# Closing subspace-rotation stage: residuals held in SBUF and an unrolled software pipeline over the eight samples

A Trainium2 kernel in raw Bass, reviewed for correctness before it was run.

## The reference

~~~python
import numpy as np
import jax
import jax.numpy as jnp
def _softmax(x, axis=-1):
    return jax.nn.softmax(x, axis=axis)
def _gelu(x):
    return jax.nn.gelu(x, approximate=True)
def _silu(x):
    return jax.nn.silu(x)
def _sigmoid(x):
    return jax.nn.sigmoid(x)
def _layernorm(x, axis=-1, eps=1e-05):
    m = jnp.mean(x, axis=axis, keepdims=True)
    v = jnp.var(x, axis=axis, keepdims=True)
    return (x - m) / jnp.sqrt(v + eps)
def _scatter_add(tgt, idx, src, axis=0):
    return tgt.at[idx].add(src)
def _segment_sum(src, seg, n):
    return jax.ops.segment_sum(src, seg, n)
kernel_name = 'mk_cond_seq_d2_seqx_r4_137086'
def setup_inputs(seed: int=0):
    np.random.seed(seed)
    _w = jnp.asarray
    def _rec_inputs():
        import jax
        import jax.numpy as jnp
        _rk = jax.random.key(seed)
        x = 1.648e-05 + 1 * jax.random.normal(jax.random.fold_in(_rk, 1), (8, 256, 288), jnp.float32)
        _lenS = 256 - jax.random.randint(jax.random.fold_in(_rk, 7), (8,), 0, max(1, 256 // 4) + 1, jnp.int32)
        _lenS2 = 256 - jax.random.randint(jax.random.fold_in(_rk, 8), (8,), 0, max(1, 256 // 4) + 1, jnp.int32)
        cond_1152 = 0.00914911 + 1.00357 * jax.random.normal(jax.random.fold_in(_rk, 11), (8, 288), jnp.float32)
        return (x, cond_1152)
    x, cond_1152 = _rec_inputs()
    def _L0_cond_setup():
        import jax, jax.numpy as jnp
        import numpy as np
        B, N, D = (8, 256, 288)
        H = 16
        HD = D // H
        HID = 4 * D
        EPS = 1e-06
        def _ln(x):
            mu = jnp.mean(x, axis=-1, keepdims=True)
            var = jnp.mean(jnp.square(x - mu), axis=-1, keepdims=True)
            return (x - mu) * jax.lax.rsqrt(var + EPS)
        def _modulate(x, shift, scale):
            return x * (1.0 + scale[:, None, :]) + shift[:, None, :]
        def _attn(x, w_qkv, b_qkv, w_proj, b_proj):
            b, n, d = x.shape
            qkv = (x @ w_qkv + b_qkv).reshape(b, n, 3, H, HD)
            q = qkv[:, :, 0].transpose(0, 2, 1, 3)
            k = qkv[:, :, 1].transpose(0, 2, 1, 3)
            v = qkv[:, :, 2].transpose(0, 2, 1, 3)
            scores = jnp.einsum('bhnd,bhmd->bhnm', q, k) * HD ** (-0.5)
            attn = jax.nn.softmax(scores, axis=-1)
            out = jnp.einsum('bhnm,bhmd->bhnd', attn, v)
            out = out.transpose(0, 2, 1, 3).reshape(b, n, d)
            return out @ w_proj + b_proj
        key = jax.random.key(seed)
        ks = jax.random.split(key, 12)
        s = 0.02
        return {'x': jax.random.normal(ks[0], (B, N, D), jnp.float32), 't_emb': jax.random.normal(ks[1], (B, D), jnp.float32), 'w_qkv': jax.random.normal(ks[2], (D, 3 * D), jnp.float32) * s, 'b_qkv': jax.random.normal(ks[3], (3 * D,), jnp.float32) * s, 'w_proj': jax.random.normal(ks[4], (D, D), jnp.float32) * s, 'b_proj': jax.random.normal(ks[5], (D,), jnp.float32) * s, 'w_fc1': jax.random.normal(ks[6], (D, HID), jnp.float32) * s, 'b_fc1': jax.random.normal(ks[7], (HID,), jnp.float32) * s, 'w_fc2': jax.random.normal(ks[8], (HID, D), jnp.float32) * s, 'b_fc2': jax.random.normal(ks[9], (D,), jnp.float32) * s, 'w_ada': jax.random.normal(ks[10], (D, 6 * D), jnp.float32) * s, 'b_ada': jax.random.normal(ks[11], (6 * D,), jnp.float32) * s}
    _L0_cond_all = _L0_cond_setup()
    _L0_cond_in = {k: v for k, v in _L0_cond_all.items() if k in ('w_qkv', 'b_qkv', 'w_proj', 'b_proj', 'w_fc1', 'b_fc1', 'w_fc2', 'b_fc2', 'w_ada', 'b_ada')}
    del _L0_cond_all
    def _L1_cond_setup():
        import jax, jax.numpy as jnp
        import numpy as np
        from jax.scipy.linalg import expm
        N, D, COND_DIM = (288, 64, 288)
        B, T = (16, 256)
        def _rotation(cond, W, b):
            v = jax.nn.silu(cond) @ W.T + b
            iu, ju = jnp.triu_indices(D, k=1)
            A = jnp.zeros((cond.shape[0], D, D), dtype=v.dtype)
            A = A.at[:, iu, ju].set(v).at[:, ju, iu].set(-v)
            return expm(A)
        key = jax.random.key(seed)
        k1, k2, k3, k4, k5 = jax.random.split(key, 5)
        x = jax.random.normal(k1, (B, T, N), dtype=jnp.float32)
        cond = jax.random.normal(k2, (B, COND_DIM), dtype=jnp.float32)
        P = jax.random.normal(k3, (N, D), dtype=jnp.float32)
        n_skew = D * (D - 1) // 2
        bound = 1.0 / np.sqrt(COND_DIM)
        W = jax.random.uniform(k4, (n_skew, COND_DIM), minval=-bound, maxval=bound, dtype=jnp.float32)
        b = jax.random.uniform(k5, (n_skew,), minval=-bound, maxval=bound, dtype=jnp.float32)
        return {'x': x, 'cond': cond, 'P': P, 'W': W, 'b': b}
    _L1_cond_all = _L1_cond_setup()
    _L1_cond_in = {k: v for k, v in _L1_cond_all.items() if k in ('P', 'W', 'b')}
    del _L1_cond_all
    return {'x': x, 'cond_1152': cond_1152, 'L0_cond_w_qkv': _L0_cond_in['w_qkv'], 'L0_cond_b_qkv': _L0_cond_in['b_qkv'], 'L0_cond_w_proj': _L0_cond_in['w_proj'], 'L0_cond_b_proj': _L0_cond_in['b_proj'], 'L0_cond_w_fc1': _L0_cond_in['w_fc1'], 'L0_cond_b_fc1': _L0_cond_in['b_fc1'], 'L0_cond_w_fc2': _L0_cond_in['w_fc2'], 'L0_cond_b_fc2': _L0_cond_in['b_fc2'], 'L0_cond_w_ada': _L0_cond_in['w_ada'], 'L0_cond_b_ada': _L0_cond_in['b_ada'], 'L1_cond_P': _L1_cond_in['P'], 'L1_cond_W': _L1_cond_in['W'], 'L1_cond_b': _L1_cond_in['b']}
def reference(x, cond_1152, L0_cond_w_qkv, L0_cond_b_qkv, L0_cond_w_proj, L0_cond_b_proj, L0_cond_w_fc1, L0_cond_b_fc1, L0_cond_w_fc2, L0_cond_b_fc2, L0_cond_w_ada, L0_cond_b_ada, L1_cond_P, L1_cond_W, L1_cond_b):
    import jax
    import jax.numpy as jnp
    def _L0_cond_ref(x, t_emb, w_qkv, b_qkv, w_proj, b_proj, w_fc1, b_fc1, w_fc2, b_fc2, w_ada, b_ada):
        import jax, jax.numpy as jnp
        import numpy as np
        B, N, D = (8, 256, 288)
        H = 16
        HD = D // H
        HID = 4 * D
        EPS = 1e-06
        def _ln(x):
            mu = jnp.mean(x, axis=-1, keepdims=True)
            var = jnp.mean(jnp.square(x - mu), axis=-1, keepdims=True)
            return (x - mu) * jax.lax.rsqrt(var + EPS)
        def _modulate(x, shift, scale):
            return x * (1.0 + scale[:, None, :]) + shift[:, None, :]
        def _attn(x, w_qkv, b_qkv, w_proj, b_proj):
            b, n, d = x.shape
            qkv = (x @ w_qkv + b_qkv).reshape(b, n, 3, H, HD)
            q = qkv[:, :, 0].transpose(0, 2, 1, 3)
            k = qkv[:, :, 1].transpose(0, 2, 1, 3)
            v = qkv[:, :, 2].transpose(0, 2, 1, 3)
            scores = jnp.einsum('bhnd,bhmd->bhnm', q, k) * HD ** (-0.5)
            attn = jax.nn.softmax(scores, axis=-1)
            out = jnp.einsum('bhnm,bhmd->bhnd', attn, v)
            out = out.transpose(0, 2, 1, 3).reshape(b, n, d)
            return out @ w_proj + b_proj
        ada = jax.nn.silu(t_emb) @ w_ada + b_ada
        shift_a, scale_a, gate_a, shift_f, scale_f, gate_f = jnp.split(ada, 6, axis=-1)
        x = x + gate_a[:, None, :] * _attn(_modulate(_ln(x), shift_a, scale_a), w_qkv, b_qkv, w_proj, b_proj)
        h = _modulate(_ln(x), shift_f, scale_f)
        h = jax.nn.gelu(h @ w_fc1 + b_fc1, approximate=True) @ w_fc2 + b_fc2
        return x + gate_f[:, None, :] * h
    def _L1_cond_ref(x, cond, P, W, b):
        import jax, jax.numpy as jnp
        import numpy as np
        from jax.scipy.linalg import expm
        N, D, COND_DIM = (288, 64, 288)
        B, T = (16, 256)
        def _rotation(cond, W, b):
            v = jax.nn.silu(cond) @ W.T + b
            iu, ju = jnp.triu_indices(D, k=1)
            A = jnp.zeros((cond.shape[0], D, D), dtype=v.dtype)
            A = A.at[:, iu, ju].set(v).at[:, ju, iu].set(-v)
            return expm(A)
        U, _ = jnp.linalg.qr(P)
        R = _rotation(cond, W, b)
        z = jnp.einsum('btn,nd->btd', x, U)
        z_rot = jnp.einsum('btd,bde->bte', z, R)
        x_rot = x + jnp.einsum('btd,nd->btn', z_rot - z, U)
        return x_rot
    x = _L0_cond_ref(x, cond_1152, L0_cond_w_qkv, L0_cond_b_qkv, L0_cond_w_proj, L0_cond_b_proj, L0_cond_w_fc1, L0_cond_b_fc1, L0_cond_w_fc2, L0_cond_b_fc2, L0_cond_w_ada, L0_cond_b_ada)
    x = _L1_cond_ref(x, cond_1152, L1_cond_P, L1_cond_W, L1_cond_b)
    return x
_drawn_inputs = setup_inputs
def setup_inputs(seed=0):
    import zlib
    import numpy as np
    out = dict(_drawn_inputs(seed))
    spreads = {}
    factors = {'L0_cond_w_qkv': 8.0,
     'L0_cond_b_qkv': 8.0,
     'L0_cond_w_proj': 8.0,
     'L0_cond_b_proj': 21.529,
     'L0_cond_b_fc1': 60.79,
     'L0_cond_b_fc2': 22.026,
     'L0_cond_b_ada': 8.0,
     'L0_cond_w_fc1': 3.304,
     'L0_cond_w_fc2': 2.947}
    for name, (base, spread) in spreads.items():
        noise = np.random.default_rng([zlib.crc32(name.encode()), seed]).standard_normal(out[name].shape)
        drawn = base * np.exp(spread * noise) if base else spread * noise
        out[name] = jnp.asarray(drawn.astype(out[name].dtype))
    for name, factor in factors.items():
        out[name] = (out[name] * factor).astype(out[name].dtype)
    return out
~~~

## The kernel before

This version passed the check below.

Parts that the change does not touch are left out, as marked.

~~~python
from contextlib import ExitStack
import numpy as np
import concourse.bass as bass
from concourse import mybir
B, N, D = 8, 256, 288
H = 16
HD = D // H
HID = 4 * D
R = 64
P128 = 128
KB, KP = 3, 96
NT = N // P128
FT = HID // P128
HG, GH = 4, 4
HEADS = [6, 5, 5]
STACK = 4 * HD
TAYLOR = 10
PER_SAMPLE_SQ = 3
SQUARINGS = (B - 1) * PER_SAMPLE_SQ
QR_STEPS = R // B
LN_EPS = 1e-6
KIND = {"shift_a": 0, "scale_a": 1, "gate_a": 2, "shift_f": 3, "scale_f": 4, "gate_f": 5}
MOD = ["shift_a", "scale_a", "shift_f", "scale_f"]
WCHUNK = 4
CHUNKS = R // WCHUNK
Q4 = B // 2
def at_least(engine, semaphore, value):
    if isinstance(value, int) and value <= 0:
        return
# ... lines 30 to 33 left out
def build(nc, t):
    f32, f32r, i32 = mybir.dt.float32, mybir.dt.float32r, mybir.dt.int32
    ALU, ACT, AX = mybir.AluOpType, mybir.ActivationFunctionType, mybir.AxisListType
    ctx, setup_ctx = ExitStack(), ExitStack()
    with ctx:
        def sb(name, shape, dt=f32, where=ctx):
            return where.enter_context(nc.sbuf_tensor(name, shape, dt))
        def sem(name):
            return ctx.enter_context(nc.semaphore(name))
# ... lines 43 to 64 left out
        X_flat = X[:].rearrange("p q j -> p (q j)")
        norm1, scl = sb("norm1", [P128, Q4]), sb("scl", [P128, Q4])
        fi = sb("fi", [P128, SQUARINGS, Q4], i32)
        flags = keep[:].bitcast(f32).rearrange("p q r -> p (q r)")[:, 0:Q4 * SQUARINGS]\
            .rearrange("p (q k) -> p q k", q=Q4)
        rowmask = sb("rowmask", [KP, KB, R + 1])
        Pm = sb("Pm", [KP, KB, R + 1])
        Uh = sb("Uh", [KP, KB, R])
        pivot = sb("pivot", [KP, KB + 1])
        sr = sb("sr", [KP, 2 * R])
        small = sb("small", [KP, 12])
        wrow = sb("wrow", [KP, R])
        gates = sb("gates", [B, 2 * D])
        wada = sb("wada", [KP, KB, 6 * D], f32, setup_ctx)
        raw_qkv = sb("raw_qkv", [KP, KB, 3 * D], f32, setup_ctx)
        raw_fc1 = sb("raw_fc1", [KP, KB, HID], f32, setup_ctx)
        raw_fc2 = sb("raw_fc2", [P128, FT, D], f32, setup_ctx)
        setup_ctx.close()
        q_st = sb("q_st", [STACK + 2, H, N], f32r)
        k_st = sb("k_st", [STACK + 2, H, N], f32r)
        probs = sb("probs", [P128, 4, 2, NT, N])
        v_aug = sb("v_aug", [P128, NT, H, 32])
        o_nrm = sb("o_nrm", [P128, HG, N])
        skew_ctx = ExitStack()
        wskew = sb("wskew", [KP, 3, KB, WCHUNK, R], f32, skew_ctx)
        skew_ctx.close()
        NG = 3
        g32 = sb("g32", [P128, NG, N])
        g_hi, g_lo = sb("g_hi", [P128, NG, N], f32r), sb("g_lo", [P128, NG, N], f32r)
        xa = sb("xa", [P128, NT, D])
        xb = sb("xb", [P128, NT, D])
        xn = sb("xn", [P128, NT, D])
        stats = sb("stats", [P128, NT, 6])
        mv = sb("mv", [P128, 2, NT, 2])
        rstd = sb("rstd", [P128, 2, NT])
        h32 = sb("h32", [KP, KB, N])
        h1_hi, h1_lo = sb("h1_hi", [KP, KB, N], f32r), sb("h1_lo", [KP, KB, N], f32r)
        h2_hi, h2_lo = sb("h2_hi", [KP, KB, N], f32r), sb("h2_lo", [KP, KB, N], f32r)
        NS = 6
        qk_hi, qk_lo = sb("qk_hi", [6 * HD, NS, N], f32r), sb("qk_lo", [6 * HD, NS, N], f32r)
        o_raw = sb("o_raw", [P128, 2, N])
        o_inv = sb("o_inv", [P128, 2, NT, GH])
        rowmax = sb("rowmax", [P128, NT, H])
        nm_hi, nm_lo = sb("nm_hi", [H, N], f32r), sb("nm_lo", [H, N], f32r)
        gate_bc = sb("gate_bc", [P128, 2 * D])
        gb2 = sb("gb2", [P128, D])
        gated = sb("gated", [P128, 2, D])
        rot_out = probs[0:R, 0:3, :, :, :].rearrange("p a b c n -> p (a b c n)")[:, 0:B * D]\
            .rearrange("p (b d) -> p b d", b=B)
        late = probs[:, 3, :, :, :].rearrange("p b c n -> p (b c n)")
        U_q = late[0:KP, 0:KB * R].rearrange("p (a j) -> p a j", a=KB)
        QT = late[:, KB * R:KB * R + D]
        UhT = late[0:R, 512:512 + D]
        Gm, L, LT, ET, UT1, Xq = (o_nrm[0:R].rearrange("p g n -> p (g n)")[:, k * R:(k + 1) * R] for k in range(6))
        dcol = small[0:R, 10:12]
        x3T = (h32[:], g32[0:KP])
        z_sb = (gated[0:R, 0, 0:N], gated[0:R, 1, 0:N])
        x_fin = (xa, xb)
        bank = ctx.enter_context(nc.psum_tensor("bank", [P128, 8, 512], f32))
        gate_dram = nc.dram_tensor("gate_scratch", (B, 2 * D), f32).ap()
        x3_dram = nc.dram_tensor("x3_scratch", (B, P128, NT, D), f32).ap()
        names = """consts ident_in wada_in wada_rest cond_in bias_in p_in qkv_in fc1_in fc2_in
        silu ada_pe gates_pe ada_out gates_out gates_stored hi_qkv hi_fc1 hi_fc2 lo_qkv split_out adab_pe adab_out ones_set ones_in pool_set
        link setup_done skew_pe skew_sum perm_pe skew_out exp_pe exp_out exp_small keep_out passed passed_pe passed_pool
        pivot_out dots_pe sr_out root_out qr_link refl_out fac_pe fac_out
        xa_in xb_in x3_stored gate_in
        stat1 stat2 mv1 mv2 eps1 eps2 rstd1 rstd2 xn1 xn2 t1_pe t2_pe h32_1 h32_2 hhi1 hhi2 h1_out h2_out
        qk_pe qk_hi_out qk_lo_out v_pe v_out max_pe max_out maxt_pe nmhi_out nm_out nm_in
        st_pe prob_out pv_pe o_out sums_pe inv_out bc_pe nrm_out proj_pe gated1 x2_out
        gb2_out x2b_out fc1_pe gelu_out ghi_out glo_out fc2k_pe gated2 x3_out
        fin_in0 fin_in1 t3_pe x3t_out x3t_rest z_pe z_out rot_pe y_out y_stored"""
        S = {n: sem(n) for n in names.split()}
        stack_in = [sem(f"stack_in{i}") for i in range(6)]
        wskew_in = [sem(f"wskew_in{i}") for i in range(3)]
        N_CONSTS = 7
        EXP_ROUNDS = TAYLOR + 2
        block = ctx.enter_context(nc.Block())
        @block.sync
        def _(sp):
            def load(dst, src, s):
                sp.dma_start(dst, src).then_inc(s, 16)
            load(scond[:], t["condT"], S["cond_in"])
            load(wada[:, :, 0:2 * D], t["w_ada"][:, :, 0:2 * D], S["wada_in"])
            load(bada[:], t["b_ada"], S["wada_in"])
            load(xa[:], t["x"][0], S["xa_in"])
            load(ident[:], t["ident"], S["ident_in"])
            load(raw_qkv[:], t["w_qkv"], S["qkv_in"])
            load(wada[:, :, 2 * D:6 * D], t["w_ada"][:, :, 2 * D:6 * D], S["wada_rest"])
            load(gates[:], t["b_gate"], S["wada_rest"])
            load(raw_fc1[:], t["w_fc1"], S["fc1_in"])
            load(bqk[:], t["b_qk"], S["bias_in"])
            load(raw_fc2[:], t["w_fc2"], S["fc2_in"])
            load(Pm[:], t["P"], S["consts"])
            load(rowmask[:], t["rowmask"], S["consts"])
            def skew_load(c):
                if c >= 3:
                    sp.wait_ge(S["skew_pe"], c - 2)
                load(wskew[:, c % 3], t["w_skew"][:, :, c * WCHUNK:(c + 1) * WCHUNK, :], wskew_in[c % 3])
            for c in range(3):
                skew_load(c)
            load(sel[:], t["sel"], S["consts"])
            load(thr[:], t["thr"], S["consts"])
            load(bskew[:], t["b_skew"], S["consts"])
            load(eye2[:], t["eye2"], S["consts"])
            load(striu[:], t["striu"], S["consts"])
            load(bv[:], t["b_v"].partition_broadcast(P128), S["bias_in"])
            load(bfc1[:], t["b_fc1"], S["bias_in"])
            load(bfc2[:], t["b_fc2"].partition_broadcast(P128), S["bias_in"])
            load(wproj[:], t["w_proj"], S["bias_in"])
            load(xb[:], t["x"][0], S["xb_in"])
            for c in range(3, CHUNKS):
                skew_load(c)
            sp.wait_ge(S["gates_out"], 1)
            load(gate_dram, gates[:], S["gates_stored"])
            sp.wait_ge(S["gates_stored"], 16)
            load(gate_bc[:], gate_dram[0, :].partition_broadcast(P128), S["gate_in"])
            sp.wait_ge(S["ones_set"], 1)
            sp.wait_ge(S["setup_done"], 1)
            load(k_st[STACK:STACK + 2, :, :].bitcast(f32), ones_r[:].bitcast(f32).unsqueeze(1).to_broadcast([2, H, N]),
                 S["ones_in"])
            def stack(n):
                at_least(sp, S["st_pe"], n * 8)
                for i in range(6):
                    h0, nh = sum(HEADS[:i // 2]), HEADS[i // 2]
                    dst = (q_st, k_st)[i % 2]
                    for low in range(2):
                        sp.wait_ge(S["qk_lo_out" if low else "qk_hi_out"], n * 6 + i + 1)
                        src = (qk_hi, qk_lo)[low]
                        for r in ((2 * low, 2 * low + 1) if i % 2 == 0 else (low, low + 2)):
                            sp.dma_start(dst[r * HD:(r + 1) * HD, h0:h0 + nh, :].bitcast(f32),
                                         src[0:nh * HD, i, :].bitcast(f32)).then_inc(stack_in[i], 16)
            def negmax(n):
                sp.wait_ge(S["nm_out"], n + 1)
                sp.dma_start(q_st[STACK:STACK + 1, :, :].bitcast(f32), nm_hi[:].bitcast(f32)).then_inc(S["nm_in"], 16)
                sp.dma_start(q_st[STACK + 1:STACK + 2, :, :].bitcast(f32), nm_lo[:].bitcast(f32)).then_inc(S["nm_in"], 16)
            def next_xa(n):
                sp.wait_ge(S["xn1"], n * NT)
                sp.dma_start(xa[:], t["x"][n]).then_inc(S["xa_in"], 16)
            def x3_to_scratch(n):
                sp.wait_ge(S["x3_out"], (n + 1) * NT)
                sp.dma_start(x3_dram[n], xb[:]).then_inc(S["x3_stored"], 16)
            def next_xb(n):
                sp.dma_start(gate_bc[:], gate_dram[bass.ds(n, 1), :].rearrange("o d -> (o d)")
                             .partition_broadcast(P128)).then_inc(S["gate_in"], 16)
                sp.wait_ge(S["x3_stored"], n * 16)
                sp.dma_start(xb[:], t["x"][n]).then_inc(S["xb_in"], 16)
            stack(0)
            next_xa(1)
            negmax(0)
            def step(i, last_attention):
                stack(i + 1)
                if not last_attention:
                    next_xa(i + 2)
                negmax(i + 1)
                x3_to_scratch(i)
                next_xb(i + 1)
            with sp.Fori(0, B - 2) as i:
                step(i, False)
            step(B - 2, True)
            x3_to_scratch(B - 1)
            sp.wait_ge(S["x3_stored"], B * 16)
            def finish_load(n, u):
                at_least(sp, S["y_stored"], (n - 1) * 16)
                sp.dma_start(x_fin[u][:], x3_dram[n]).then_inc(S[f"fin_in{u}"], 16)
            def finish_store(n, u):
                sp.wait_ge(S["y_out"], (n + 1) * NT)
                sp.dma_start(t["y"][n], x_fin[u][:]).then_inc(S["y_stored"], 16)
            finish_load(0, 0)
            finish_load(1, 1)
            with sp.Fori(0, B // 2 - 1) as i:
                for u in range(2):
                    finish_store(2 * i + u, u)
                    sp.wait_ge(S["y_stored"], (2 * i + u + 1) * 16)
                    sp.dma_start(x_fin[u][:], x3_dram[2 * i + (u + 2)]).then_inc(S[f"fin_in{u}"], 16)
            finish_store(B - 2, 0)
            finish_store(B - 1, 1)
            sp.wait_ge(S["y_stored"], 16 * B)
        @block.tensor
        def _(pe):
            def mm(out, lhsT, rhs, start, stop):
                return pe.matmul(out, lhsT, rhs, start=start, stop=stop)
            def mm3(out, lhsT, rhs, start, stop):
                mm(out, lhsT[0], rhs[0], start, False)
                mm(out, lhsT[0], rhs[1], False, False)
                return mm(out, lhsT[1], rhs[0], False, stop)
            def ada(m0, done):
                for m in range(m0, m0 + 2):
                    for fb in range(KB):
                        c = KIND[MOD[m]] * D + fb * KP
                        o = (m * KB + fb) * B
                        for kb in range(KB):
                            last = mm(bank[0:KP, 2 + m0 // 2, o:o + B], wada[:, kb, c:c + KP], scond[:, kb, :],
                                      kb == 0, kb == KB - 1)
                last.then_inc(S[done], 1)
            def gate_rows():
                for g, name in enumerate(("gate_a", "gate_f")):
                    for kb in range(KB):
                        last = mm(bank[0:B, 4 + g, 0:D], scond[:, kb, :],
                                  wada[:, kb, KIND[name] * D:(KIND[name] + 1) * D], kb == 0, kb == KB - 1)
                last.then_inc(S["gates_pe"], 1)
            def halves(out, lhsT, rhs):
                for f in range(2):
                    last = mm(out(slice(f * R, (f + 1) * R)), lhsT(slice(f * R, (f + 1) * R)),
                              rhs(slice(f * R, (f + 1) * R)), True, True)
                return last
            def skew(c):
                pe.wait_ge(wskew_in[c % 3], 16 * (c // 3 + 1))
                for jj in range(0, WCHUNK, 2):
                    for kb in range(KB):
                        pair = (c * WCHUNK + jj) // 2
                        last = mm(bank[:, 6, pair:B * R // 2:R // 2],
                                  wskew[:, c % 3, kb, jj:jj + 2, :].rearrange("p j i -> p (j i)"), scond[:, kb, :],
                                  kb == 0, kb == KB - 1)
                last.then_inc(S["skew_pe"], 1)
            def skew_place():
                pe.wait_ge(S["skew_sum"], 1)
                for odd in range(2):
                    for f in range(2):
                        half = slice(odd * R, (odd + 1) * R)
                        last = mm(bank[f * R:(f + 1) * R, 7 - odd, 0:Q4 * R // 2], ident[half, half],
                                  X_flat[half, f * Q4 * R // 2:(f + 1) * Q4 * R // 2], True, True)
                last.then_inc(S["perm_pe"], 1)
            def per_sample(bk, o, lhsT, rhs):
# ... lines 288 to 314 left out
            def qr(n, k, bk, o):
# ... lines 316 to 319 left out
                mm(bank[0:KP, bk, o + R:o + 2 * R], pivot[:, KB:KB + 1].to_broadcast([KP, KP]), Pm[:, 0, 0:R],
                   True, True).then_inc(S["dots_pe"], 1)
            def factor(k):
                pe.wait_ge(S["fac_out"], k + 1)
# ... lines 324 to 343 left out
                else:
                    for q in range(Q4):
                        b = (k - 10) * Q4 + q
                        p = slice(b // Q4 * R, (b // Q4 + 1) * R)
                        last = mm(bank[0:R, 4 + q, 0:D], XT[p, q, :], QT[p, :], True, True)
                last.then_inc(S["fac_pe"], 1)
            def transpose_rows(bk, src, done):
# ... lines 351 to 356 left out
            def t1(n):
                pe.wait_ge(S["xn1"], (n + 1) * NT)
                transpose_rows(0, xn, S["t1_pe"])
            def qk(n, i):
                if i == 0:
# ... lines 362 to 378 left out
            def max_scores(n, h):
# ... lines 380 to 385 left out
                for tt in range(NT):
                    last = mm(bank[:, 4 + h % 2, tt * N:(tt + 1) * N], q_st[0:STACK, h, tt * P128:(tt + 1) * P128],
                              k_st[0:STACK, h, :], True, True)
                last.then_inc(S["max_pe"], 1)
            def max_transpose(n):
                pe.wait_ge(S["max_out"], (n + 1) * H)
                pe.wait_ge(S["sr_out"], n * QR_STEPS + 5)
                for tt in range(NT):
                    last = pe.transpose(bank[0:H, 7, tt * P128:(tt + 1) * P128], rowmax[:, tt, :], ident[:])
                last.then_inc(S["maxt_pe"], 1)
            def scores(n, i):
                if i == 0:
                    pe.wait_ge(S["nm_in"], (n + 1) * 32)
                    pe.wait_ge(S["ones_in"], 16)
                if i >= 2:
                    pe.wait_ge(S["prob_out"], n * 8 + i - 1)
                for hh in range(2):
                    for tt in range(NT):
                        last = mm(bank[:, 2 + i % 2 * 2 + hh, tt * N:(tt + 1) * N],
                                  k_st[:, 2 * i + hh, tt * P128:(tt + 1) * P128], q_st[:, 2 * i + hh, :], True, True)
                last.then_inc(S["st_pe"], 1)
            def pv(n, g):
                pe.wait_ge(S["prob_out"], n * 8 + 2 * g + 2)
                if g == 0:
                    pe.wait_ge(S["v_out"], (n + 1) * NT)
                    pe.wait_ge(S["nm_out"], n + 1)
                if g == 1:
                    pe.wait_ge(S["sr_out"], n * QR_STEPS + 6)
                if g >= 2:
                    pe.wait_ge(S["nrm_out"], n * HG + g - 1)
                for tt in range(NT):
                    for j in range(GH):
                        h = GH * g + j
                        last = mm(bank[32 * j:32 * j + 32, 6 + g % 2, 0:N], v_aug[:, tt, h, :],
                                  probs[:, h // 2 % 4, h % 2, tt, :], tt == 0, tt == NT - 1)
                last.then_inc(S["pv_pe"], 1)
            def sums(n, g):
                pe.wait_ge(S["o_out"], n * HG + (g + 1))
                for tt in range(NT):
                    last = mm(bank[:, 6 + g % 2, N + tt * GH:N + (tt + 1) * GH],
                              o_raw[:, g % 2, tt * P128:(tt + 1) * P128], sel[:, 0:P128:32], True, True)
                last.then_inc(S["sums_pe"], 1)
            def spread(n, g):
                pe.wait_ge(S["inv_out"], n * HG + (g + 1))
                for tt in range(NT):
                    for j in range(GH):
                        last = mm(bank[32 * j:32 * j + 32, 6 + g % 2, N + tt * P128:N + (tt + 1) * P128],
                                  o_inv[:, g % 2, tt, j:j + 1].to_broadcast([P128, 32]), ident[:], True, True)
                last.then_inc(S["bc_pe"], 1)
            def proj(n):
                pe.wait_ge(S["nrm_out"], (n + 1) * HG)
                for tt in range(NT):
                    for g in range(HG):
                        last = mm(bank[:, tt, 0:D], o_nrm[:, g, tt * P128:(tt + 1) * P128], wproj[:, g, :],
                                  g == 0, g == HG - 1)
                    last.then_inc(S["proj_pe"], 1)
            def t2(n):
                pe.wait_ge(S["xn2"], (n + 1) * NT)
                transpose_rows(4, xn, S["t2_pe"])
            def fc1(n, j):
                if j == 0:
# ... lines 447 to 490 left out
            MAX_HEADS = [(), (0, 1), (2, 3), (4, 5), (6, 7), (8, 9), (10, 11, 12), (13, 14, 15), ()]
# ... lines 492 to 554 left out
            attention(0, False)
            with pe.Fori(0, B - 2) as i:
                step(i, False)
            step(B - 2, True)
            n = B - 1
            spread(n, 3)
            pe.wait_ge(S["sr_out"], R)
            proj(n)
            t2(n)
            fc1(n, 0)
            pe.wait_ge(S["x2_out"], (n + 1) * NT)
            for j in range(1, FT):
                fc1(n, j)
                factor(j - 1)
                if j >= 2:
                    fc2(n, j - 2)
            factor(FT - 1)
            fc2(n, FT - 2)
            factor(FT)
            fc2(n, FT - 1)
            factor(FT + 1)
            factor(FT + 2)
            pe.wait_ge(S["fac_out"], FT + 4)
            with pe.Fori(0, B // 2) as i:
                for u in range(2):
                    pe.wait_ge(S[f"fin_in{u}"], i * 16 + 16)
                    transpose_rows(2 * u, x_fin[u], S["t3_pe"])
                for u in range(2):
                    pe.wait_ge(S["x3t_out"], i * 2 + (u + 1))
                    pe.wait_ge(S["x3t_rest"], i * 2 + (u + 1))
                    for kb in range(KB):
                        last = mm(bank[0:R, 2 * u + 1, N:2 * N], U_q[:, kb, :], x3T[u][:, kb, :], kb == 0, kb == KB - 1)
                    last.then_inc(S["z_pe"], 1)
                for u in range(2):
                    pe.wait_ge(S["z_out"], i * 2 + (u + 1))
                    for tt in range(NT):
                        mm(bank[:, 4 + 2 * u + tt, 0:D], z_sb[u][:, tt * P128:(tt + 1) * P128],
                           rot_out[:, bass.ds(i * 2 + u, 1), :].rearrange("p o d -> p (o d)"), True, True)\
                            .then_inc(S["rot_pe"], 1)
        @block.scalar
        def _(act):
            def split(raw, hi, arrived, done):
                act.wait_ge(S[arrived], 16)
                act.activation(hi[:], raw[:], ACT.Copy).then_inc(S[done], 1)
            def h1(n):
                for kb in range(KB):
                    act.wait_ge(S["h32_1"], n * KB + (kb + 1))
                    act.activation(h1_hi[:, kb, :], h32[:, kb, :], ACT.Copy).then_inc(S["hhi1"], 1)
            def qk(n):
                for i in range(6):
                    nh = HEADS[i // 2]
                    act.wait_ge(S["qk_pe"], n * 6 + i + 1)
                    at_least(act, stack_in[i], n * 64)
                    act.activation(qk_hi[0:nh * HD, i, :], bank[0:nh * HD, 2 + i % 4, 0:N], ACT.Identity,
                                   bias=bqk[0:nh * HD, i:i + 1]).then_inc(S["qk_hi_out"], 1)
            def h2(n):
                for kb in range(KB):
                    act.wait_ge(S["h32_2"], n * KB + kb + 1)
                    act.activation(h2_hi[:, kb, :], h32[:, kb, :], ACT.Copy).then_inc(S["hhi2"], 1)
            def exp(n, i):
                act.wait_ge(S["st_pe"], n * 8 + i + 1)
                at_least(act, S["pv_pe"], n * HG + i // 2 - 1 if i >= 4 else n * HG)
                act.activation(probs[:, i % 4].rearrange("p h t n -> p (h t n)"),
                               bank[:, 2 + i % 2 * 2:4 + i % 2 * 2, :].rearrange("p h n -> p (h n)"),
                               ACT.Exp, scale=float(HD) ** -0.5).then_inc(S["prob_out"], 1)
            def o_copy(n, g):
                act.wait_ge(S["pv_pe"], n * HG + g + 1)
                at_least(act, S["nrm_out"], n * HG + g - 1 if g >= 1 else n * HG)
                act.activation(o_raw[:, g % 2, :], bank[:, 6 + g % 2, 0:N], ACT.Copy).then_inc(S["o_out"], 1)
            def attention(n, last_attention):
                for i in range(4):
# ... lines 626 to 636 left out
            def gelu(n):
                for j in range(FT):
                    act.wait_ge(S["fc1_pe"], n * FT + j + 1)
                    if j >= NG:
                        act.wait_ge(S["fc2k_pe"], n * FT + j - 2)
                    act.activation(g32[:, j % NG, :], bank[:, 2 + j % 2, 0:N], ACT.Gelu_apprx_tanh,
                                   bias=bfc1[:, j:j + 1]).then_inc(S["gelu_out"], 1)
                    act.wait_ge(S["gelu_out"], n * FT + j + 1)
                    act.activation(g_hi[:, j % NG, :], g32[:, j % NG, :], ACT.Copy).then_inc(S["ghi_out"], 1)
            def step(i, last_attention):
                qk(i + 1)
                h2(i)
                gelu(i)
                attention(i + 1, last_attention)
            act.wait_ge(S["cond_in"], 16)
            act.activation(scond[:], scond[:], ACT.Silu).then_inc(S["silu"], 1)
            split(raw_qkv, wqkv_hi, "qkv_in", "hi_qkv")
            h1(0)
            split(raw_fc1, wfc1_hi, "fc1_in", "hi_fc1")
            split(raw_fc2, wfc2_hi, "fc2_in", "hi_fc2")
            act.wait_ge(S["bias_in"], 16 * 5)
            qk(0)
            attention(0, False)
            with act.Fori(0, B - 2) as i:
                step(i, False)
            step(B - 2, True)
            h2(B - 1)
            gelu(B - 1)
            with act.Fori(0, B // 2) as i:
                for u in range(2):
                    act.wait_ge(S["t3_pe"], i * 2 + (u + 1))
                    act.activation(x3T[u][:, 2, :], bank[0:KP, 2 * u + 1, 0:N], ACT.Copy).then_inc(S["x3t_rest"], 1)
                for u in range(2):
                    act.wait_ge(S["z_pe"], i * 2 + (u + 1))
                    act.activation(z_sb[u], bank[0:R, 2 * u + 1, N:2 * N], ACT.Copy).then_inc(S["z_out"], 1)
        @block.gpsimd
        def _(pool):
            def rstd_of(w, n, mv_sem, eps_sem, out_sem):
                by_register(pool, mv_sem, (n + 1) * NT, S["passed_pool"])
                pool.tensor_scalar(rstd[:, w, :], mv[:, w, :, 1], LN_EPS, None, ALU.add).then_inc(eps_sem, 1)
                pool.wait_ge(eps_sem, n + 1)
                pool.tensor_tensor(rstd[:, w, :], rstd[:, w, :], power[:, 0:1].to_broadcast([P128, NT]),
                                   ALU.pow).then_inc(out_sem, 1)
            def root(n, k):
                pool.wait_ge(S["sr_out"], n * QR_STEPS + (k + 1))
                pool.tensor_tensor(small[:, 0:1], sr[:, bass.ds(n * QR_STEPS + k, 1)], power[0:KP, 1:2],
                                   ALU.pow).then_inc(S["root_out"], 1)
            def x2_bias(n):
                pool.wait_ge(S["gate_in"], (n + 1) * 16)
                pool.tensor_tensor(gb2[:], gate_bc[:, D:2 * D], bfc2[:], ALU.mult).then_inc(S["gb2_out"], 1)
                pool.wait_ge(S["gb2_out"], n + 1)
                pool.wait_ge(S["xn2"], (n + 1) * NT)
                pool.tensor_tensor(xb[:], xb[:], gb2[:].unsqueeze(1).to_broadcast([P128, NT, D]),
                                   ALU.add).then_inc(S["x2b_out"], 1)
            def g_low(n, j):
                pool.wait_ge(S["ghi_out"], n * FT + j + 1)
# ... lines 693 to 717 left out
            attention(0, False)
            with pool.Fori(0, B - 2) as i:
                step(i, False)
            step(B - 2, True)
            rstd_of(1, B - 1, S["mv2"], S["eps2"], S["rstd2"])
            x2_bias(B - 1)
# ... lines 724 to 726 left out
        def _(dve):
# ... lines 728 to 738 left out
            def skew_sum():
                dve.wait_ge(S["skew_pe"], CHUNKS)
                dve.tensor_tensor(X_flat.rearrange("p (b k) -> p b k", b=B),
                                  bank[:, 6, 0:B * R // 2].rearrange("p (b k) -> p b k", b=B),
                                  bskew[:].unsqueeze(1).to_broadcast([P128, B, R // 2]), ALU.add).then_inc(S["skew_sum"], 1)
                dve.wait_ge(S["perm_pe"], 1)
                for odd in range(2):
# ... lines 746 to 778 left out
            LINKS = 6
# ... lines 780 to 859 left out
            def h32_of(n, kb, bk, m, out_sem):
                col = bass.ds(n, 1)
                dve.tensor_scalar(h32[:, kb, :], bank[0:KP, bk + kb // 2, kb % 2 * N:kb % 2 * N + N],
                                  mod[:, (m + 1) * KB + kb, col], mod[:, m * KB + kb, col],
                                  ALU.mult, ALU.add).then_inc(out_sem, 1)
            def h1(n):
                dve.wait_ge(S["t1_pe"], n + 1)
# ... lines 867 to 882 left out
            def qk_low(n, i):
                nh = HEADS[i // 2]
                dve.wait_ge(S["qk_hi_out"], n * 6 + i + 1)
                dve.scalar_tensor_tensor(qk_lo[0:nh * HD, i, :], bank[0:nh * HD, 2 + i % 4, 0:N],
                                         bqk[0:nh * HD, i:i + 1], qk_hi[0:nh * HD, i, :].bitcast(f32),
                                         ALU.add, ALU.subtract).then_inc(S["qk_lo_out"], 1)
            def v_out(n):
                for tt in range(NT):
                    dve.wait_ge(S["v_pe"], n * NT + tt + 1)
                    dve.tensor_tensor(v_aug[:, tt, :, 0:HD], bank[:, tt, 0:D].rearrange("p (h d) -> p h d", d=HD),
                                      bv[:].rearrange("p (h d) -> p h d", d=HD), ALU.add).then_inc(S["v_out"], 1)
            def row_max(n, h):
                dve.wait_ge(S["max_pe"], n * H + h + 1)
# ... lines 896 to 912 left out
            def x2(n):
# ... lines 914 to 918 left out
                for tt in range(NT):
                    dve.wait_ge(S["gated1"], n * NT + tt + 1)
                    dve.tensor_tensor(xb[:, tt, :], xb[:, tt, :], gated[:, tt, :], ALU.add).then_inc(S["x2_out"], 1)
            def x3(n):
                dve.wait_ge(S["fc2k_pe"], (n + 1) * FT)
# ... lines 924 to 926 left out
                for tt in range(NT):
                    dve.wait_ge(S["gated2"], n * NT + tt + 1)
                    dve.tensor_tensor(xb[:, tt, :], xb[:, tt, :], gated[:, tt, :], ALU.add).then_inc(S["x3_out"], 1)
            def attention(n, last_attention):
                if not last_attention:
# ... lines 932 to 981 left out
            def modulation(m0, done):
                dve.wait_ge(S[done], 1)
                rows = slice(m0 * KB, (m0 + 2) * KB)
                link(dve.tensor_tensor(mod[:, rows, :],
                                       bank[0:KP, 2 + m0 // 2, m0 * KB * B:(m0 + 2) * KB * B]
                                       .rearrange("p (m b) -> p m b", b=B),
                                       bada[:, rows].unsqueeze(2).to_broadcast([KP, 2 * KB, B]), ALU.add))
                scale = mod[:, (m0 + 1) * KB:(m0 + 2) * KB, :]
                link(dve.tensor_scalar(scale, scale, 1.0, None, ALU.add))
            norm_apply(0, 0, xa, S["rstd1"], S["xn1"])
            dve.wait_ge(S["wada_in"], 32)
            modulation(0, "ada_pe")
# ... lines 994 to 999 left out
            dve.tensor_tensor(gates[:].rearrange("p (g d) -> p g d", g=2), bank[0:B, 4:6, 0:D],
                              gates[:].rearrange("p (g d) -> p g d", g=2), ALU.add).then_inc(S["gates_out"], 1)
            split_low(raw_fc1, wfc1_hi, wfc1_lo, "hi_fc1", "split_out")
            dve.wait_ge(S["consts"], 16 * N_CONSTS)
# ... lines 1004 to 1022 left out
                row_max(0, h)
            neg_max(0)
            attention(0, False)
            with dve.Fori(0, B - 2) as i:
                step(i, False)
            step(B - 2, True)
            n = B - 1
            normalize(n, 3)
            qr_second(n, 7)
            x2(n)
            norm_stats(n, 1, xb, S["stat2"], S["mv2"])
            norm_apply(n, 1, xb, S["rstd2"], S["xn2"])
            h2(n)
            h2_low(n)
            dve.tensor_copy(small[0:1, 11:12], small[0:1, 0:1]).then_inc(S["fac_out"], 1)
            for k in range(FT + 3):
                factor(k)
            x3(n)
            with dve.Fori(0, B // 2) as i:
                for u in range(2):
                    dve.wait_ge(S["t3_pe"], i * 2 + (u + 1))
                    dve.tensor_copy(x3T[u][:, 0:2, :].rearrange("p a n -> p (a n)"),
                                    bank[0:KP, 2 * u, :]).then_inc(S["x3t_out"], 1)
                for u in range(2):
                    for tt in range(NT):
                        dve.wait_ge(S["rot_pe"], i * 4 + (2 * u + tt + 1))
                        dve.tensor_tensor(x_fin[u][:, tt, :], x_fin[u][:, tt, :], bank[:, 4 + 2 * u + tt, 0:D],
                                          ALU.add).then_inc(S["y_out"], 1)
def layouts(a):
    def blocks(w, p=KP):
        w = np.asarray(w)
        return np.ascontiguousarray(w.reshape(-1, p, w.shape[-1]).transpose(1, 0, 2))
    f = np.float32
    o = {}
    o["x"] = np.ascontiguousarray(np.asarray(a["x"]).reshape(B, NT, P128, D).transpose(0, 2, 1, 3))
    o["condT"] = blocks(np.asarray(a["cond_1152"]).T)
    o["w_ada"] = blocks(a["L0_cond_w_ada"])
    b_ada = np.asarray(a["L0_cond_b_ada"]).reshape(6, KB, KP)
    o["b_ada"] = np.ascontiguousarray(b_ada[[KIND[m] for m in MOD]].reshape(-1, KP).T)
    gate = np.concatenate([b_ada[KIND["gate_a"]].reshape(-1), b_ada[KIND["gate_f"]].reshape(-1)])
    o["b_gate"] = np.ascontiguousarray(np.stack([gate] * B))
    order = []
    for qk in range(2):
        for i, nh in enumerate(HEADS):
            h0 = sum(HEADS[:i])
            order += [qk * D + (h0 + h) * HD + d for d in range(HD) for h in range(nh)]
# ... lines 1069 to 1102 left out
    o["thr"] = np.tile((2.0 ** np.arange(SQUARINGS)).astype(f), (P128, 1))
    return o
def kernel(**inputs):
    import concourse.bacc as bacc
    from concourse.bass_utils import run_bass_kernel_spmd
    arrays = layouts(inputs)
    nc = bacc.Bacc("TRN2", target_bir_lowering=False, num_devices=1)
    t = {n: nc.dram_tensor("in_" + n, a.shape, mybir.dt.from_np(a.dtype), kind="ExternalInput").ap() for n, a in arrays.items()}
    t["y"] = nc.dram_tensor("y", (B, P128, NT, D), mybir.dt.float32, kind="ExternalOutput").ap()
# ... lines 1112 to 1116 left out
~~~

## The change

The last stage should stop reloading each sample's residual one at a time through `xa` and `xb`. Once attention is over, `q_st` (widened to 128 partitions) is dead, so seven samples are loaded back into it at once and the eighth is used straight from `xb`, which saves its trip through DRAM. The transposes, subspace projection, rotation and final add are unrolled over samples and staggered across PE, ACT and DVE, with ping-pong `x3T`, `z_sb` and PSUM banks. Results go to `xa` and `xn` alternately, so that the store of one sample overlaps the arithmetic of the next.

~~~diff
--- before.py
+++ after.py
@@ -79,9 +79,9 @@
         raw_qkv = sb("raw_qkv", [KP, KB, 3 * D], f32, setup_ctx)
         raw_fc1 = sb("raw_fc1", [KP, KB, HID], f32, setup_ctx)
         raw_fc2 = sb("raw_fc2", [P128, FT, D], f32, setup_ctx)
         setup_ctx.close()
-        q_st = sb("q_st", [STACK + 2, H, N], f32r)
+        q_st = sb("q_st", [P128, H, N], f32r)
         k_st = sb("k_st", [STACK + 2, H, N], f32r)
         probs = sb("probs", [P128, 4, 2, NT, N])
         v_aug = sb("v_aug", [P128, NT, H, 32])
         o_nrm = sb("o_nrm", [P128, HG, N])
@@ -118,9 +118,11 @@
         Gm, L, LT, ET, UT1, Xq = (o_nrm[0:R].rearrange("p g n -> p (g n)")[:, k * R:(k + 1) * R] for k in range(6))
         dcol = small[0:R, 10:12]
         x3T = (h32[:], g32[0:KP])
         z_sb = (gated[0:R, 0, 0:N], gated[0:R, 1, 0:N])
-        x_fin = (xa, xb)
+        x_back = q_st[:].bitcast(f32).rearrange("p h n -> p (h n)")
+        x_fin = [x_back[:, n * NT * D:(n + 1) * NT * D].rearrange("p (t d) -> p t d", t=NT) for n in range(B - 1)] + [xb]
+        y_sb = (xa, xn)
         bank = ctx.enter_context(nc.psum_tensor("bank", [P128, 8, 512], f32))
         gate_dram = nc.dram_tensor("gate_scratch", (B, 2 * D), f32).ap()
         x3_dram = nc.dram_tensor("x3_scratch", (B, P128, NT, D), f32).ap()
         names = """consts ident_in wada_in wada_rest cond_in bias_in p_in qkv_in fc1_in fc2_in
@@ -131,9 +133,9 @@
         stat1 stat2 mv1 mv2 eps1 eps2 rstd1 rstd2 xn1 xn2 t1_pe t2_pe h32_1 h32_2 hhi1 hhi2 h1_out h2_out
         qk_pe qk_hi_out qk_lo_out v_pe v_out max_pe max_out maxt_pe nmhi_out nm_out nm_in
         st_pe prob_out pv_pe o_out sums_pe inv_out bc_pe nrm_out proj_pe gated1 x2_out
         gb2_out x2b_out fc1_pe gelu_out ghi_out glo_out fc2k_pe gated2 x3_out
-        fin_in0 fin_in1 t3_pe x3t_out x3t_rest z_pe z_out rot_pe y_out y_stored"""
+        fin_in t3_pe x3t_out x3t_rest z_pe z_out rot_pe y_out y_stored"""
         S = {n: sem(n) for n in names.split()}
         stack_in = [sem(f"stack_in{i}") for i in range(6)]
         wskew_in = [sem(f"wskew_in{i}") for i in range(3)]
         N_CONSTS = 7
@@ -220,25 +222,14 @@
                 next_xb(i + 1)
             with sp.Fori(0, B - 2) as i:
                 step(i, False)
             step(B - 2, True)
-            x3_to_scratch(B - 1)
-            sp.wait_ge(S["x3_stored"], B * 16)
-            def finish_load(n, u):
-                at_least(sp, S["y_stored"], (n - 1) * 16)
-                sp.dma_start(x_fin[u][:], x3_dram[n]).then_inc(S[f"fin_in{u}"], 16)
-            def finish_store(n, u):
+            sp.wait_ge(S["st_pe"], B * 8)
+            for n in range(B - 1):
+                load(x_fin[n], x3_dram[n], S["fin_in"])
+            for n in range(B):
                 sp.wait_ge(S["y_out"], (n + 1) * NT)
-                sp.dma_start(t["y"][n], x_fin[u][:]).then_inc(S["y_stored"], 16)
-            finish_load(0, 0)
-            finish_load(1, 1)
-            with sp.Fori(0, B // 2 - 1) as i:
-                for u in range(2):
-                    finish_store(2 * i + u, u)
-                    sp.wait_ge(S["y_stored"], (2 * i + u + 1) * 16)
-                    sp.dma_start(x_fin[u][:], x3_dram[2 * i + (u + 2)]).then_inc(S[f"fin_in{u}"], 16)
-            finish_store(B - 2, 0)
-            finish_store(B - 1, 1)
+                load(t["y"][n], y_sb[n % 2][:], S["y_stored"])
             sp.wait_ge(S["y_stored"], 16 * B)
         @block.tensor
         def _(pe):
             def mm(out, lhsT, rhs, start, stop):
@@ -401,9 +392,9 @@
                     pe.wait_ge(S["prob_out"], n * 8 + i - 1)
                 for hh in range(2):
                     for tt in range(NT):
                         last = mm(bank[:, 2 + i % 2 * 2 + hh, tt * N:(tt + 1) * N],
-                                  k_st[:, 2 * i + hh, tt * P128:(tt + 1) * P128], q_st[:, 2 * i + hh, :], True, True)
+                                  k_st[:, 2 * i + hh, tt * P128:(tt + 1) * P128], q_st[0:STACK + 2, 2 * i + hh, :], True, True)
                 last.then_inc(S["st_pe"], 1)
             def pv(n, g):
                 pe.wait_ge(S["prob_out"], n * 8 + 2 * g + 2)
                 if g == 0:
@@ -573,25 +564,37 @@
             factor(FT)
             fc2(n, FT - 1)
             factor(FT + 1)
             factor(FT + 2)
+            def x3_turn(n):
+                if n == 0:
+                    pe.wait_ge(S["fin_in"], 16 * (B - 1))
+                if n == B - 1:
+                    pe.wait_ge(S["x3_out"], B * NT)
+                transpose_rows(2 * (n % 2), x_fin[n], S["t3_pe"])
+            def subspace(n):
+                pe.wait_ge(S["x3t_out"], n + 1)
+                pe.wait_ge(S["x3t_rest"], n + 1)
+                for kb in range(KB):
+                    last = mm(bank[0:R, 4 + n % 2, 0:N], U_q[:, kb, :], x3T[n % 2][:, kb, :], kb == 0, kb == KB - 1)
+                last.then_inc(S["z_pe"], 1)
+            def rotate(n):
+                pe.wait_ge(S["z_out"], n + 1)
+                at_least(pe, S["y_out"], n * NT)
+                for tt in range(NT):
+                    mm(bank[:, 6 + tt, 0:D], z_sb[n % 2][:, tt * P128:(tt + 1) * P128], rot_out[:, n, :],
+                       True, True).then_inc(S["rot_pe"], 1)
             pe.wait_ge(S["fac_out"], FT + 4)
-            with pe.Fori(0, B // 2) as i:
-                for u in range(2):
-                    pe.wait_ge(S[f"fin_in{u}"], i * 16 + 16)
-                    transpose_rows(2 * u, x_fin[u], S["t3_pe"])
-                for u in range(2):
-                    pe.wait_ge(S["x3t_out"], i * 2 + (u + 1))
-                    pe.wait_ge(S["x3t_rest"], i * 2 + (u + 1))
-                    for kb in range(KB):
-                        last = mm(bank[0:R, 2 * u + 1, N:2 * N], U_q[:, kb, :], x3T[u][:, kb, :], kb == 0, kb == KB - 1)
-                    last.then_inc(S["z_pe"], 1)
-                for u in range(2):
-                    pe.wait_ge(S["z_out"], i * 2 + (u + 1))
-                    for tt in range(NT):
-                        mm(bank[:, 4 + 2 * u + tt, 0:D], z_sb[u][:, tt * P128:(tt + 1) * P128],
-                           rot_out[:, bass.ds(i * 2 + u, 1), :].rearrange("p o d -> p (o d)"), True, True)\
-                            .then_inc(S["rot_pe"], 1)
+            pe.wait_ge(S["x3_out"], B * NT)
+            x3_turn(0)
+            x3_turn(1)
+            for n in range(B):
+                subspace(n)
+                if n >= 1:
+                    rotate(n - 1)
+                if n + 2 < B:
+                    x3_turn(n + 2)
+            rotate(B - 1)
         @block.scalar
         def _(act):
             def split(raw, hi, arrived, done):
                 act.wait_ge(S[arrived], 16)
@@ -661,15 +664,22 @@
                 step(i, False)
             step(B - 2, True)
             h2(B - 1)
             gelu(B - 1)
-            with act.Fori(0, B // 2) as i:
-                for u in range(2):
-                    act.wait_ge(S["t3_pe"], i * 2 + (u + 1))
-                    act.activation(x3T[u][:, 2, :], bank[0:KP, 2 * u + 1, 0:N], ACT.Copy).then_inc(S["x3t_rest"], 1)
-                for u in range(2):
-                    act.wait_ge(S["z_pe"], i * 2 + (u + 1))
-                    act.activation(z_sb[u], bank[0:R, 2 * u + 1, N:2 * N], ACT.Copy).then_inc(S["z_out"], 1)
+            def x3_turned(n):
+                act.wait_ge(S["t3_pe"], n + 1)
+                if n >= 2:
+                    act.wait_ge(S["z_pe"], n - 1)
+                act.activation(x3T[n % 2][:, 2, :], bank[0:KP, 2 * (n % 2) + 1, 0:N], ACT.Copy).then_inc(S["x3t_rest"], 1)
+            x3_turned(0)
+            x3_turned(1)
+            for n in range(B):
+                act.wait_ge(S["z_pe"], n + 1)
+                if n >= 2:
+                    act.wait_ge(S["rot_pe"], (n - 1) * NT)
+                act.activation(z_sb[n % 2], bank[0:R, 4 + n % 2, 0:N], ACT.Copy).then_inc(S["z_out"], 1)
+                if n + 2 < B:
+                    x3_turned(n + 2)
         @block.gpsimd
         def _(pool):
             def rstd_of(w, n, mv_sem, eps_sem, out_sem):
                 by_register(pool, mv_sem, (n + 1) * NT, S["passed_pool"])
@@ -1037,18 +1047,25 @@
             dve.tensor_copy(small[0:1, 11:12], small[0:1, 0:1]).then_inc(S["fac_out"], 1)
             for k in range(FT + 3):
                 factor(k)
             x3(n)
-            with dve.Fori(0, B // 2) as i:
-                for u in range(2):
-                    dve.wait_ge(S["t3_pe"], i * 2 + (u + 1))
-                    dve.tensor_copy(x3T[u][:, 0:2, :].rearrange("p a n -> p (a n)"),
-                                    bank[0:KP, 2 * u, :]).then_inc(S["x3t_out"], 1)
-                for u in range(2):
-                    for tt in range(NT):
-                        dve.wait_ge(S["rot_pe"], i * 4 + (2 * u + tt + 1))
-                        dve.tensor_tensor(x_fin[u][:, tt, :], x_fin[u][:, tt, :], bank[:, 4 + 2 * u + tt, 0:D],
-                                          ALU.add).then_inc(S["y_out"], 1)
+            def x3_turned(n):
+                dve.wait_ge(S["t3_pe"], n + 1)
+                if n >= 2:
+                    dve.wait_ge(S["z_pe"], n - 1)
+                dve.tensor_copy(x3T[n % 2][:, 0:2, :].rearrange("p a n -> p (a n)"),
+                                bank[0:KP, 2 * (n % 2), :]).then_inc(S["x3t_out"], 1)
+            x3_turned(0)
+            x3_turned(1)
+            for n in range(B):
+                if n + 2 < B:
+                    x3_turned(n + 2)
+                for tt in range(NT):
+                    dve.wait_ge(S["rot_pe"], n * NT + tt + 1)
+                    if n >= 2:
+                        dve.wait_ge(S["y_stored"], (n - 1) * 16)
+                    dve.tensor_tensor(y_sb[n % 2][:, tt, :], x_fin[n][:, tt, :], bank[:, 6 + tt, 0:D],
+                                      ALU.add).then_inc(S["y_out"], 1)
 def layouts(a):
     def blocks(w, p=KP):
         w = np.asarray(w)
         return np.ascontiguousarray(w.reshape(-1, p, w.shape[-1]).transpose(1, 0, 2))
~~~

## The check

The check is the build for the chip, then a run in the instruction-level simulator with its race detector on. The run must end, and the outputs must be finite and agree with the reference within bounds. The ways it can end:

A. it passes
B. a data race: two accesses to the same memory (SBUF, PSUM or DRAM) that nothing orders, a PSUM bank conflict among them
C. a semaphore race: a wait that different increments can meet, or an increment or clear that is not ordered with a wait and can change what the wait sees
D. deadlock or hang: instructions wait on each other for ever, whether the build finds the cycle, the simulator stops, or the run times out
E. NaN or inf turns up in an output or on the way
F. wrong values: finite, but they differ from the reference by more than the check allows
G. a read of memory that was never written or still holds another tile's data, or an access out of bounds
H. the build refuses the kernel: no space, an operand or instruction that the hardware rules do not allow, or a check of the builder such as low-precision accumulation
I. the chip stops the program with an error

## The review, before the run

**Least trusted: `y_stored`, the ping-pong of `y_sb`.** DVE writes `y_sb[n % 2]` and SP stores it. Reuse is guarded by `dve.wait_ge(S["y_stored"], (n - 1) * 16)` for `n >= 2`.

SP runs `sp.wait_ge(S["y_out"], (n + 1) * NT)` and then `load(t["y"][n], y_sb[n % 2][:], S["y_stored"])`. It never waits for one store before issuing the next.

With n = 2:
- DVE finishes sample 0 (`y_out` = 2) and SP issues store 0 from `xa`.
- DVE writes sample 1 into `xn` with no store wait (`y_out` = 4), and SP issues store 1.
- DVE then waits for `y_stored >= 16` before overwriting `xa`.

Stores 0 and 1 can both be in flight, and up to 32 increments can arrive. Sixteen of them may be a mixture of the two, or all from store 1. The Trainium skill's "DMA: Bandwidth & Descriptors" says that completion is not FIFO per issuing engine, and that a shared semaphore needs one per in-flight slot.

The same ambiguity returns at n = 3 to 7. The wait for `(n - 1) * 16` is meant for store n-2, while store n-1 may already be adding to the count.

The old code had no such wait: inside its loop SP waited for `(2 * i + u + 1) * 16` after every store, and only the last two stores overlapped, under a wait for the full total. The rest of the kernel also keeps one semaphore per slot (`wskew_in[c % 3]`, `stack_in[i]`) or waits for totals. If the detector took one queue's completions as ordered, this would pass; no line here supplies that order.

**`q_st` as `x_back`.** The size is 7 * 576 = 4032 floats against 16 * 256 = 4096. `sp.wait_ge(S["st_pe"], B * 8)` comes after the last score matmul, and PE completes in order, so earlier `max_scores` reads are also done. `scores` now slices `q_st[0:STACK + 2, ...]`. Safe.

**`x3_dram`.** Samples 0 to 6 are stored. `next_xb(7)` waits for `x3_stored` = 112 on SP before the reloads. Sample 7 comes from `xb`, and PE waits for `x3_out` = 16. Safe.

**`fin_in`.** Seven loads give 112, and the only wait is for 112, the total. DVE inherits the order through `rot_pe`. Safe.

**Banks 0–3.** `x3_turn(n+2)` follows `subspace(n)`, which waited for both copies of turn n. The first turns follow `x3_out` = 16, hence the fc2 and gelu readers. Safe.

**Banks 4 and 5.** `subspace(n)` overwrites what ACT read for n-2. `rotate(n-2)`, one trip earlier, waited for `z_out >= n-1`. Safe.

**Banks 6 and 7.** `rotate(n)` waits for `y_out >= n * NT`. The first use follows `fac_out` = FT + 4 = 13, which is 1 + 12 increments. Safe.

**`x3T`.** Reuse waits for `z_pe >= n-1`, so subspace n-2 is complete, on both ACT and DVE; they write disjoint rows. Earlier readers of `h32` and `g32` precede `x3_out` through fc1 and fc2. Safe.

**`z_sb`.** ACT waits for `rot_pe >= (n-1) * NT`, so rotation n-2 is complete. The old `gated` readers precede `x3_out`. Safe.

**First writes of `xa` and `xn`.** The final normalisation and the `t2` transposes come earlier on DVE's path. Safe.

**Deadlock.** DVE turns sample n+2 before adding sample n. PE needs that turn at `subspace(n+2)` and needs `y_out` only for the preceding sample. Counts close: `t3_pe`, `z_pe` and `z_out` reach 8, `rot_pe` and `y_out` reach 16, `y_stored` reaches 128. No cycle.

**Build and numerics.** `q_st` costs the same bytes per partition. The f32 bitcast matches the earlier stacking DMAs. The transposes and fp32 matmuls keep their arithmetic. Every `x_fin` and `y_sb` element is written before use.

Chances: A 22%, B 8%, C 61%, D 2%, E 1%, F 2%, G 2%, H 2%, I 0%.

Forecast: C

## The result

The version failed with a semaphore race.

~~~text
SemaphoreRace: DVE (I-4792) waits for semaphore $208 y_stored >= 16, which can be met by SP (I-302) (incremented it to 16) and also by SP (I-304) (incremented it to 32): on hardware the wait may pass after either.
~~~

## The repair

A later version passed the same check. Against the failing version:

~~~diff
--- before.py
+++ after.py
@@ -128,20 +128,21 @@
         names = """consts ident_in wada_in wada_rest cond_in bias_in p_in qkv_in fc1_in fc2_in
         silu ada_pe gates_pe ada_out gates_out gates_stored hi_qkv hi_fc1 hi_fc2 lo_qkv split_out adab_pe adab_out ones_set ones_in pool_set
         link setup_done skew_pe skew_sum perm_pe skew_out exp_pe exp_out exp_small keep_out passed passed_pe passed_pool
         pivot_out dots_pe sr_out root_out qr_link refl_out fac_pe fac_out
         xa_in xb_in x3_stored gate_in
         stat1 stat2 mv1 mv2 eps1 eps2 rstd1 rstd2 xn1 xn2 t1_pe t2_pe h32_1 h32_2 hhi1 hhi2 h1_out h2_out
         qk_pe qk_hi_out qk_lo_out v_pe v_out max_pe max_out maxt_pe nmhi_out nm_out nm_in
         st_pe prob_out pv_pe o_out sums_pe inv_out bc_pe nrm_out proj_pe gated1 x2_out
         gb2_out x2b_out fc1_pe gelu_out ghi_out glo_out fc2k_pe gated2 x3_out
-        fin_in t3_pe x3t_out x3t_rest z_pe z_out rot_pe y_out y_stored"""
+        fin_in t3_pe x3t_out x3t_rest z_pe z_out rot_pe y_out"""
         S = {n: sem(n) for n in names.split()}
+        y_stored = [sem(f"y_stored{i}") for i in range(2)]
         stack_in = [sem(f"stack_in{i}") for i in range(6)]
         wskew_in = [sem(f"wskew_in{i}") for i in range(3)]
         N_CONSTS = 7
         EXP_ROUNDS = TAYLOR + 2
         block = ctx.enter_context(nc.Block())
         @block.sync
         def _(sp):
             def load(dst, src, s):
                 sp.dma_start(dst, src).then_inc(s, 16)
@@ -222,20 +223,21 @@
                 next_xb(i + 1)
             with sp.Fori(0, B - 2) as i:
                 step(i, False)
             step(B - 2, True)
             sp.wait_ge(S["st_pe"], B * 8)
             for n in range(B - 1):
                 load(x_fin[n], x3_dram[n], S["fin_in"])
             for n in range(B):
                 sp.wait_ge(S["y_out"], (n + 1) * NT)
-                load(t["y"][n], y_sb[n % 2][:], S["y_stored"])
-            sp.wait_ge(S["y_stored"], 16 * B)
+                load(t["y"][n], y_sb[n % 2][:], y_stored[n % 2])
+            for u in range(2):
+                sp.wait_ge(y_stored[u], 16 * B // 2)
         @block.tensor
         def _(pe):
             def mm(out, lhsT, rhs, start, stop):
                 return pe.matmul(out, lhsT, rhs, start=start, stop=stop)
             def mm3(out, lhsT, rhs, start, stop):
                 mm(out, lhsT[0], rhs[0], start, False)
                 mm(out, lhsT[0], rhs[1], False, False)
                 return mm(out, lhsT[1], rhs[0], False, stop)
             def ada(m0, done):
@@ -1056,19 +1058,19 @@
                                 bank[0:KP, 2 * (n % 2), :]).then_inc(S["x3t_out"], 1)
             x3_turned(0)
             x3_turned(1)
             for n in range(B):
                 if n + 2 < B:
                     x3_turned(n + 2)
                 for tt in range(NT):
                     dve.wait_ge(S["rot_pe"], n * NT + tt + 1)
                     if n >= 2:
-                        dve.wait_ge(S["y_stored"], (n - 1) * 16)
+                        dve.wait_ge(y_stored[n % 2], n // 2 * 16)
                     dve.tensor_tensor(y_sb[n % 2][:, tt, :], x_fin[n][:, tt, :], bank[:, 6 + tt, 0:D],
                                       ALU.add).then_inc(S["y_out"], 1)
 def layouts(a):
     def blocks(w, p=KP):
         w = np.asarray(w)
         return np.ascontiguousarray(w.reshape(-1, p, w.shape[-1]).transpose(1, 0, 2))
     f = np.float32
     o = {}
     o["x"] = np.ascontiguousarray(np.asarray(a["x"]).reshape(B, NT, P128, D).transpose(0, 2, 1, 3))
~~~

## Why

**The fault.** SP stores all eight results under one semaphore, with no wait of its own for one store to complete before it issues the next:

`sp.wait_ge(S["y_out"], (n + 1) * NT)`
`load(t["y"][n], y_sb[n % 2][:], S["y_stored"])`

DVE decides when a ping-pong buffer is free with `dve.wait_ge(S["y_stored"], (n - 1) * 16)`, guarded by `if n >= 2`. The author's meaning of the number is clear from the indices: n-1 stores finished, so store n-2 is among them. The count does not say which stores finished.

**How the message comes about.** The value 16 in the message fits only n = 2, since (2 - 1) * 16 = 16. The events up to there are these:

- DVE adds sample 0 into `xa`. `y_out` reaches 2, and SP issues store 0.
- DVE adds sample 1 into `xn`, which waits for no store. `y_out` reaches 4, and SP issues store 1.
- DVE reaches n = 2 and waits for `y_stored >= 16` before it overwrites `xa`.

SP's pass over the stores is in order, so the increment to 16 belongs to store 0 and the increment to 32 to store 1. These are I-302 and I-304 in the message. Nothing makes store 1 wait for store 0, so the 16 may be reached by either, or by parts of both. Of the two, only store 0 reads `xa`, so passing on store 1's increments could release a buffer that is still being read.

The wait is inside the loop over `tt` and so occurs twice at n = 2. The message does not say which of the two I-4792 is, and the explanation does not depend on it.

The simulator stopped at n = 2. By the same count, n = 3 waits for 32 while stores 0 to 2 can have been issued, so up to 48 can arrive. The pattern continues to n = 7, but no report of those later trips is shown.

The version before had no such gap. Inside its loop SP followed each store with `sp.wait_ge(S["y_stored"], (2 * i + u + 1) * 16)`. Only the last two stores could overlap, and the one wait after them asked for the total, `16 * B`.

**The repair.** It makes `y_stored` a list of two semaphores, one for each buffer of `y_sb`.

- `load(t["y"][n], y_sb[n % 2][:], y_stored[n % 2])` counts a store on its own buffer's semaphore.
- `dve.wait_ge(y_stored[n % 2], n // 2 * 16)` waits for every store of that buffer issued so far. At n = 2 that is 16 on semaphore 0, with only store 0 on it. At n = 3 it is 16 on semaphore 1, with only store 1. At n = 4 it is 32 on semaphore 0, with stores 0 and 2.

Store n cannot add early, because SP waits for `y_out` to reach `(n + 1) * NT`, and DVE makes that last increment only after its own wait. Store 2 likewise cannot be issued before store 0 has completed. Each wait therefore asks for the most its semaphore can hold at that moment, and only one set of increments can meet it.

This cures the fault, since the wait now names the store that used the buffer. The two final waits for `16 * B // 2`, which is 64 each, and the removal of the name from `names` follow from the split. Every line of the repair belongs to it. The rest of the new pipeline stayed as it was and passed the same check.

## On a chip

Yes, it can do harm: if some of store 1's engine completions fill the count before all of store 0's have arrived, DVE may write sample 2 into `xa` while store 0 still reads it, and parts of `y[0]` can come out wrong. The Trainium skill's "DMA: Bandwidth & Descriptors" says that completions on one issuing engine are not FIFO, and reports stale data seen on trn2 when two DMAs in flight shared a semaphore. This kernel was not run on a chip in anything shown, so how often it would happen is not known.

## The review in hindsight

The review named the fault, the wait and the letter. The deciding step was "SP runs … It never waits for one store before issuing the next", followed by the count at n = 2, where up to 32 increments can stand against a wait for 16. That matches the tool's message in both values.

It also compared the new loop with the old one, which waited for each store, and so found the order that the change had removed. Its one stated doubt, that completions of one queue might be taken as ordered, was answered by the run: both increments came from SP and the detector still refused the wait.

The items it closed as safe on `x_back`, `fin_in`, the banks, `x3T` and `z_sb` are in lines that the repair left alone, and the repaired version passed. No real flaw shows.

## What to carry to other kernels

When a serial store loop is turned into a ping-pong, count for each wait on the store semaphore how many increments can have been issued by then. If that maximum exceeds the number waited for, and nothing makes the later transfers wait for the earlier ones, the wait does not say which transfer finished, even when one engine issued them all. Give each buffer its own semaphore and wait for the total issued on it, and check that the next store on that buffer cannot start before the wait has passed.
